# A change to a kernel

A Trainium2 kernel in Tile. Each change is traced through the code before it is run; then its result is given, and at the end why.

## The inputs

From the reference program:

~~~python
kernel_name = 'mk_gnn_resnorm_d1_gnn_r8_62d724'
~~~

The reference program's inputs, by name, type and shape:

~~~text
x: float32 [8192, 256]
src: int32 [131072]
dst: int32 [131072]
edge_attr_64: float32 [131072, 64]
L0_gnn_w_e: float32 [64, 256]
L0_gnn_b_e: float32 [256]
L0_gnn_w1: float32 [256, 256]
L0_gnn_b1: float32 [256]
L0_gnn_w2: float32 [256, 256]
L0_gnn_b2: float32 [256]
L0_gnn_bn1_g: float32 [256]
L0_gnn_bn1_b: float32 [256]
L0_gnn_in_w: float32 [768, 256]
L0_gnn_in_b: float32 [768]
L0_gnn_out_w: float32 [256, 256]
L0_gnn_out_b: float32 [256]
L0_gnn_bn2_g: float32 [256]
L0_gnn_bn2_b: float32 [256]
L0_gnn_m_w1: float32 [256, 512]
L0_gnn_m_b1: float32 [512]
L0_gnn_m_w2: float32 [512, 256]
L0_gnn_m_b2: float32 [256]
L0_gnn_bn3_g: float32 [256]
L0_gnn_bn3_b: float32 [256]
~~~

## The kernel

This version passes the check below.

~~~python
from contextlib import ExitStack
import concourse.bass as bass
import concourse.tile as tile
from concourse import mybir
from concourse.bass import ds
from concourse.masks import make_identity
from concourse._compat import with_exitstack
FP = mybir.dt.float32
I32 = mybir.dt.int32
AF = mybir.ActivationFunctionType
ALU = mybir.AluOpType
AX = mybir.AxisListType
PSUM = bass.MemoryType.PSUM
DRAM = bass.MemoryType.DRAM
PE = mybir.EngineType.PE
P = 128
N, C, E, ED, H, NPG = 8192, 256, 131072, 64, 4, 32
DH = C // H
KC = C // P
BE = 1024
NB = E // BE
NH = 4
WN = P // NH
TJ = BE // NH // P
TB = NH * TJ
QR = 32
EQ = P // QR
NPB = N // NB
WB = 160
WL = 48
CH = 512
NCH = N // CH
BPC = NB // NCH
TN = CH // P
GT = P // NPG
NX = 20
ND = 2
NV = 26
TAIL = 104
SPLIT = 122
AGG_ROWS = N + 2 * P
AHEAD = 10.0
LATE = 12.0
TAIL_LATE = 10.6
TE = 1
RS = 1.0 / (1.0 + 1e-5) ** 0.5
LN_EPS = 1e-5
REST = -1.0
PAUSE = -2.0
def slack(b):
    p = min(max(0.5, b / NB), (b + 1) / NB) if b < NB // 2 else max(min(0.5, (b + 1) / NB), b / NB)
    return min(WL, -8 * (-(2 + 2 * WL * (p * (1 - p)) ** 0.5) // 8))
SLACK = [int(slack(b)) for b in range(NB)]
def first_node(b):
    return b * NPB - SLACK[b]
def window(b):
    return NPB + 2 * SLACK[b]
VECS = ["b1", "b2", "bn1_g", "bn1_b", "in_b", "out_b", "bn2_g", "bn2_b", "m_b1", "m_b2", "bn3_g", "bn3_b"]
@with_exitstack
def gnn_kernel(ctx: ExitStack, tc: tile.TileContext, x, src, dst, edge_attr, w, out):
    nc = tc.nc
    const = ctx.enter_context(tc.tile_pool(name="const", bufs=1))
    dram = ctx.enter_context(tc.tile_pool(name="dram", bufs=1, space=DRAM))
    srcd = const.tile([P, ND * NH, TJ], I32, name="srcd")
    for b in range(ND):
        for m in range(EQ):
            (nc.sync, nc.scalar)[m % 2].dma_start(
                srcd[m * QR : (m + 1) * QR, b * NH : (b + 1) * NH, :],
                src[b * BE : (b + 1) * BE].rearrange("(g j r m) -> m r g j", j=TJ, r=QR, m=EQ)[m],
            )
    ident = const.tile([P, P], FP, name="ident")
    make_identity(nc, ident)
    iota_n = const.tile([P, WB], FP, name="iota_n")
    nc.gpsimd.iota(iota_n, pattern=[[1, WB]], base=0, channel_multiplier=0, allow_small_or_imprecise_dtypes=True)
    iota_p = const.tile([P, 1], FP, name="iota_p")
    nc.gpsimd.iota(iota_p, pattern=[[0, 1]], base=0, channel_multiplier=1, allow_small_or_imprecise_dtypes=True)
    eps_t = const.tile([P, 1], FP, name="eps_t")
    nc.vector.memset(eps_t, LN_EPS)
    sel = const.tile([P, P], FP, name="sel")
    nc.vector.memset(sel, 0.0)
    for h in range(2):
        nc.vector.memset(sel[h * ED : h * ED + 1, :], 1.0)
    xb = dram.tile([N, C], FP, name="xb")
    agg = dram.tile([AGG_ROWS, C], FP, name="agg")
    srci = const.tile([P, NB, TB], I32, name="srci")
    rel = const.tile([P, NB, TB], FP, name="rel")
    wrow = const.tile([P, NB], FP, name="wrow")
    width = const.tile([1, 1], I32, name="width")
    we = const.tile([P, C], FP, name="we")
    be = const.tile([P, C], FP, name="be")
    w1 = const.tile([P, KC, C], FP, name="w1")
    w2 = const.tile([P, KC, C], FP, name="w2")
    mw1 = const.tile([P, KC, 2 * C], FP, name="mw1")
    mw2 = const.tile([P, 2 * KC, C], FP, name="mw2")
    inT = const.tile([P, KC, 3 * C], FP, name="inT")
    outT = const.tile([P, KC, C], FP, name="outT")
    nrows = sum(w[v].shape[0] // P for v in VECS)
    vec = const.tile([P, nrows], FP, name="vec")
    col = {}
    r = 0
    for v in VECS:
        n = w[v].shape[0] // P
        col[v] = (r, n)
        r += n
    def v_(name, i=0, n=1):
        return vec[:, col[name][0] + i : col[name][0] + i + n]
    bd = const.tile([P, TN, H, GT, NPG], FP, name="bd")
    s1 = const.tile([P, KC], FP, name="s1")
    s2 = const.tile([P, KC], FP, name="s2")
    s3 = const.tile([P, KC], FP, name="s3")
    s12 = const.tile([P, KC], FP, name="s12")
    cA = const.tile([P, KC], FP, name="cA")
    c3 = const.tile([P, KC], FP, name="c3")
    diag = const.tile([P, KC, P], FP, name="diag")
    c3row = const.tile([P, C], FP, name="c3row")
    fast = ExitStack()
    epool = fast.enter_context(tc.tile_pool(name="edge", bufs=1))
    npool = fast.enter_context(tc.tile_pool(name="node", bufs=1))
    pps = fast.enter_context(tc.tile_pool(name="fast_ps", bufs=1, space=PSUM))
    def bank():
        return pps.tile([P, CH], FP, name="at", tag="at", bufs=3)
    def bank2():
        return pps.tile([P, 2, CH], FP, name="pe", tag="pe", bufs=2)
    xs_of, fetches, marks, mark_at = {}, [], [], [0.0, 0]
    def matmul(ps, *args, **kw):
        ins = nc.tensor.matmul(ps, *args, **kw).ins
        if marks and marks[-1][1] is ps.tensor:
            marks.pop()
        marks.append([mark_at[0], ps.tensor, ins])
    def begin(t, spread=0.0):
        new = marks[mark_at[1] :]
        for i, mark in enumerate(new):
            mark[0] += spread * (i + 1) / len(new)
        mark_at[:] = [t, len(marks)]
    def hold_fetches():
        i = 0
        for n, fetch in enumerate(fetches):
            if n:
                tc.add_manual_dep(
                    fetch, fetches[n - 1].name,
                    mybir.DependencyInfo(mybir.DependencyClass.NoSync, mybir.DependencyReason.DATA), reason="in order",
                )
            while i < len(marks) and marks[i][0] <= n * 1.254 - AHEAD:
                i += 1
            if i:
                tc.add_manual_dep(
                    fetch, marks[i - 1][2].name,
                    mybir.DependencyInfo(mybir.DependencyClass.Sync, mybir.DependencyReason.DATA), reason="hold",
                )
    def gather(b):
        xs = epool.tile([P, NH, TJ, C], FP, name="xs", tag="xs", bufs=4)
        for h in range(NH):
            for j in range(TJ):
                idx = srcd[:, b * NH + h, j : j + 1] if b < ND else srci[:, b, h * TJ + j : h * TJ + j + 1]
                fetches.append(
                    nc.gpsimd.indirect_dma_start(
                        out=xs[:, h, j, :],
                        out_offset=None,
                        in_=x if b < NX else xb[:, :],
                        in_offset=bass.IndirectOffsetOnAxis(ap=idx, axis=0),
                    ).ins
                )
        xs_of[b] = xs
    ea_of = {}
    def load_edges(b):
        ea = ea_of[b] = epool.tile([P, QR + NH * EQ * ED], FP, name="ea", tag="ea", bufs=2)
        for j in range(TJ):
            for i in range(ED // QR):
                p0, c0 = j * ED + i * QR, (1 - i) * QR
                nc.sync.dma_start(
                    ea[p0 : p0 + QR, c0 : c0 + NH * EQ * ED].rearrange("r (g d) -> r g d", g=NH),
                    edge_attr[b * BE : (b + 1) * BE, :].rearrange("(g j r m) d -> j r g (m d)", j=TJ, r=QR, m=EQ)[j],
                )
    gather(0)
    gather(1)
    eaT_of, spots = {}, []
    def between():
        for do in spots:
            do()
    def edge_transpose(b):
        ea = ea_of.pop(b)
        eaT = eaT_of[b] = epool.tile([P, NH * EQ, QR], FP, name="eaT", tag="eaT", bufs=2)
        nc.vector.transpose(eaT, ea[:, QR:].rearrange("p (g d) -> p g d", d=ED)[:, :, :QR])
    pe_of, msg_of, oh_of, pw_of, newest = {}, {}, {}, {}, {}
    def edge_products(b, pairs=range(0, NH, 2)):
        eaT = eaT_of[b].rearrange("p (h m) r -> p h (m r)", h=NH)
        for h in pairs:
            pe = bank2().rearrange("p i (u c) -> p i u c", u=2)
            half = [slice(i * ED, (i + 1) * ED) for i in range(2)]
            if b < NX:
                for i, rows in enumerate(half):
                    matmul(
                        pe[:, i], sel[rows, :], be[rows, None, :].to_broadcast([ED, 2, C]), start=True, stop=False, skip_group_check=True
                    )
            for u in range(2):
                for i, rows in enumerate(half):
                    matmul(
                        pe[:, i, u, :], eaT[rows, h + u], we[rows, :], start=(b >= NX), stop=True, skip_group_check=True
                    )
            pe_of[b, h] = pe
    def next_edges(b):
        if b < NB:
            edge_transpose(b)
        if b + 2 < NB:
            load_edges(b + 2)
    def edge_messages(b, pairs=range(0, NH, 2), of_pair=range(2)):
        xs = xs_of[b]
        if b not in msg_of:
            msg_of[b] = epool.tile([P, NH, TJ, C], FP, name="msg", tag="msg", bufs=3)
        msg = msg_of[b]
        n = 2 if b < NB - 1 else 1
        for h in pairs:
            pe = pe_of[b, h]
            for u in of_pair[::n]:
                hs = slice(h + u, h + u + n)
                for js in [slice(0, TJ)] if n == 2 or h + u < NH - 1 else [slice(j, j + 1) for j in range(TJ)]:
                    nc.vector.tensor_add(
                        msg[:, hs, js].rearrange("p u i c -> p i u c"), pe[:, js, u : u + n, :],
                        xs[:, hs, js].rearrange("p u i c -> p i u c"),
                    )
                    nc.scalar.activation(msg[:, hs, js], msg[:, hs, js], AF.Relu)
        between()
    def edge_hot(b):
        oh = oh_of[b] = epool.tile([P, TB, WN], FP, name="oh", tag="oh", bufs=2)
        for t0 in range(0, TB, TB // 2):
            ts = slice(t0, t0 + TB // 2)
            nc.vector.tensor_tensor(
                oh[:, ts],
                iota_n[:, None, :WN].to_broadcast([P, TB // 2, WN]),
                rel[:, b, ts, None].to_broadcast([P, TB // 2, WN]),
                ALU.is_equal,
            )
    def group_sums(pw, i, b, turns):
        for h, j in turns:
            matmul(
                pw[h * WN : (h + 1) * WN, i, :], oh_of[b][:, h * TJ + j, :], msg_of[b][:, h, j, :],
                start=(j == 0), stop=(j == TJ - 1), skip_group_check=True,
            )
    def some_sums(b, turns):
        if b not in pw_of:
            pw_of[b] = pps.tile([P, 2, C], FP, name="pw", tag="pw", bufs=1)
        group_sums(pw_of[b], 0, b, turns)
    def edge_sums(blocks):
        n = len(blocks)
        pw = pw_of.pop(blocks[0], None)
        if pw is None:
            pw = pps.tile([P, 2, C], FP, name="pw", tag="pw", bufs=1)
            for i, b in enumerate(blocks):
                group_sums(pw, i, b, [(h, j) for j in range(TJ) for h in range(NH)])
        ws = epool.tile([P, 2, C], FP, name="ws", tag="ws", bufs=2)
        newest["ws"] = nc.scalar.copy(ws[:, :n], pw[:, :n]).ins
        oh2 = epool.tile([P, 2, WB], FP, name="oh2", tag="oh2")
        for i, b in enumerate(blocks):
            wn = window(b)
            nc.vector.tensor_scalar(oh2[:, i, :wn], iota_n[:, :wn], wrow[:, b : b + 1], None, ALU.is_equal)
        return blocks, ws, oh2
    def edge_place(blocks, ws, oh2):
        l2 = pps.tile([P, KC, C], FP, name="l2", tag="pw", bufs=1)
        last = len(blocks) - 1
        n = first_node(blocks[0])
        for i, b in enumerate(blocks):
            at, wn = first_node(b) - n, window(b)
            for k in range(KC):
                matmul(
                    l2[:, k, at : at + wn], ws[:, i, k * P : (k + 1) * P], oh2[:, i, :wn],
                    start=(i == 0 and k == 0), stop=(i == last), skip_group_check=True,
                )
        end = max(first_node(b) + window(b) for b in blocks)
        for c in range(max(n, 0) // CH, (min(end, N) - 1) // CH + 1):
            assert chunk[c]["v"]
            a, z = max(n, c * CH), min(end, (c + 1) * CH)
            xT = chunk[c]["xT"][:, :, a - c * CH : z - c * CH]
            newest["xT"] = nc.vector.tensor_add(xT, l2[:, :, a - n : z - n], xT).ins
    chunk = [{} for _ in range(NCH)]
    stated = [True]
    def load_nodes(n0, st, pool):
        xn = st["xn"] = pool.tile([P, TN, C], FP, name="xn", tag="xn", bufs=4)
        nc.sync.dma_start(xn, x[ds(n0, CH), :].rearrange("(t p) c -> p t c", p=P))
    with tc.tile_pool(name="setup", bufs=1) as sp:
        srci_r = npool.tile([P, BE], I32, name="srci_r", tag="y")
        nc.sync.dma_start(srci_r, src.rearrange("(s e) -> s e", s=NB))
        load_edges(0)
        dsti_r = npool.tile([P, BE], I32, name="dsti_r", tag="h1")
        for h in range(2):
            nc.sync.dma_start(we[h * ED : (h + 1) * ED, :], w["w_e"])
        load_edges(1)
        nc.sync.dma_start(be, w["b_e"][None, :].to_broadcast([P, C]))
        nc.sync.dma_start(dsti_r, dst.rearrange("(s e) -> s e", s=NB))
        in_r = npool.tile([P, 3 * KC, C], FP, name="in_r", tag="m1")
        out_r = npool.tile([P, KC, C], FP, name="out_r", tag="vn")
        vec_r = npool.tile([nrows, P], FP, name="vec_r", tag="pr")
        for v in VECS:
            r, n = col[v]
            nc.sync.dma_start(vec_r[r : r + n, :], w[v].rearrange("(r p) -> r p", p=P))
        nc.sync.dma_start(in_r, w["in_w"].rearrange("(o p) c -> p o c", p=P))
        load_nodes(0, chunk[0], npool)
        nc.sync.dma_start(out_r, w["out_w"].rearrange("(o p) c -> p o c", p=P))
        load_nodes(CH, chunk[1], npool)
        srcf = npool.tile([P, NH * TJ, EQ, QR], FP, name="srcf", tag="zT")
        nc.vector.tensor_copy(srcf, srci_r.rearrange("s (t r m) -> s t m r", r=QR, m=EQ))
        for h in range(NH):
            ps = bank()[:, : TJ * NB].rearrange("p (j s) -> p j s", j=TJ)
            for j in range(TJ):
                nc.tensor.transpose(ps[:, j, :], srcf[:, h * TJ + j].rearrange("s m r -> s (m r)"), ident)
            nc.vector.tensor_copy(srci[:, :, h * TJ : (h + 1) * TJ].rearrange("p s j -> p j s"), ps)
        for b in range(2):
            edge_transpose(b)
            load_edges(b + 2)
        edge_products(0)
        next_edges(2)
        edge_messages(0)
        nc.vector.memset(bd, 0.0)
        def turned(rows, cols, no):
            for o in range(no):
                ps = bank()[:, : KC * P].rearrange("p (k n) -> p k n", k=KC)
                for k in range(KC):
                    nc.tensor.transpose(ps[:, k, :], rows[:, o, k * P : (k + 1) * P], ident)
                nc.scalar.copy(cols[:, :, o * P : (o + 1) * P], ps)
        turned(in_r, inT, 3 * KC)
        ps = bank()[:, :nrows]
        nc.tensor.transpose(ps, vec_r, ident[:nrows, :nrows])
        nc.vector.tensor_copy(vec, ps)
        for s, g in ((s1, "bn1_g"), (s2, "bn2_g"), (s3, "bn3_g")):
            nc.vector.tensor_scalar(s, v_(g, 0, KC), RS, None, ALU.mult)
        nc.vector.tensor_add(s12, s1, s2)
        t1 = sp.tile([P, KC], FP, name="t1")
        t2 = sp.tile([P, KC], FP, name="t2")
        nc.vector.tensor_mul(t1, s1, v_("b2", 0, KC))
        nc.vector.tensor_mul(t2, s2, v_("out_b", 0, KC))
        nc.vector.tensor_add(t1, t1, v_("bn1_b", 0, KC))
        nc.vector.tensor_add(t2, t2, v_("bn2_b", 0, KC))
        nc.vector.tensor_add(cA, t1, t2)
        t3 = sp.tile([P, KC], FP, name="t3")
        nc.vector.tensor_mul(t3, s3, v_("m_b2", 0, KC))
        nc.vector.tensor_add(c3, t3, v_("bn3_b", 0, KC))
        turned(out_r, outT, KC)
        dstf = npool.tile([P, NH * TJ, EQ, QR], FP, name="dstf", tag="oT")
        nc.vector.tensor_copy(dstf, dsti_r.rearrange("s (t r m) -> s t m r", r=QR, m=EQ))
        dst3 = dstf.rearrange("s (h j) m r -> s h (j m r)", j=TJ)
        lo = sp.tile([P, NH], FP, name="lo")
        hi = sp.tile([P, NH], FP, name="hi")
        nc.vector.tensor_reduce(lo, dst3, AX.X, ALU.min)
        nc.vector.tensor_reduce(hi, dst3, AX.X, ALU.max)
        for h in range(NH):
            nc.vector.tensor_scalar(dst3[:, h], dst3[:, h], lo[:, h : h + 1], None, ALU.subtract)
        for h in range(NH):
            ps = bank()[:, : TJ * NB].rearrange("p (j s) -> p j s", j=TJ)
            for j in range(TJ):
                nc.tensor.transpose(ps[:, j, :], dstf[:, h * TJ + j].rearrange("s m r -> s (m r)"), ident)
            nc.vector.tensor_copy(rel[:, :, h * TJ : (h + 1) * TJ].rearrange("p s j -> p j s"), ps)
        base = sp.tile([P, 1], FP, name="base")
        top = sp.tile([P, 1], FP, name="top")
        wide_by = sp.tile([P, 1], FP, name="wide_by")
        ups = [b for b in range(1, NB) if SLACK[b] != SLACK[b - 1]]
        assert all(abs(SLACK[b] - SLACK[b - 1]) == 8 for b in ups)
        fell = [b for b in ups if SLACK[b] < SLACK[b - 1]]
        nc.vector.tensor_scalar(wide_by, iota_p, float(ups[0]), None, ALU.is_ge)
        for b in ups[1:]:
            nc.vector.scalar_tensor_tensor(
                wide_by, iota_p, float(b), wide_by, op0=ALU.is_lt if b in fell else ALU.is_ge, op1=ALU.add
            )
        nc.vector.tensor_scalar(wide_by, wide_by, 8.0, float(SLACK[0] - 8 * len(fell)), ALU.mult, ALU.add)
        nc.vector.tensor_scalar(base, iota_p, float(NPB), wide_by, ALU.mult, ALU.subtract)
        nc.vector.tensor_scalar(top, iota_p, float(NPB), wide_by, ALU.mult, ALU.add)
        over = sp.tile([P, 3, NH], FP, name="over")
        nc.vector.tensor_sub(over[:, 0, :], hi, lo)
        nc.vector.tensor_scalar(over[:, 0, :], over[:, 0, :], float(WN - 1), None, ALU.subtract)
        nc.vector.tensor_scalar(lo, lo, base, None, ALU.subtract)
        nc.vector.tensor_scalar(over[:, 1, :], lo, -1.0, None, ALU.mult)
        nc.vector.tensor_scalar(over[:, 2, :], hi, top, float(NPB - 1), ALU.subtract, ALU.subtract)
        worst = sp.tile([P, 1], FP, name="worst")
        nc.vector.tensor_reduce(worst, over.rearrange("p a h -> p (a h)"), AX.X, ALU.max)
        lo2 = npool.tile([P, NH, WN], FP, name="lo2", tag="qk")
        nc.vector.tensor_copy(lo2, lo[:, :, None].to_broadcast([P, NH, WN]))
        iota_w = sp.tile([P, 1], FP, name="iota_w")
        nc.vector.tensor_copy(iota_w, iota_p)
        for h in range(1, NH):
            step = sp.tile([P, 1], FP, name="step", tag="step", bufs=2)
            nc.vector.tensor_scalar(step, iota_p, float(h * WN), float(-WN), ALU.is_ge, ALU.mult)
            nc.vector.tensor_add(iota_w, iota_w, step)
        ps = bank()[:, : 2 * NB].rearrange("p (i s) -> p i s", i=2)
        nc.tensor.transpose(ps[:, 0, :], lo2.rearrange("p h n -> p (h n)"), ident)
        nc.tensor.transpose(ps[:, 1, :], worst.to_broadcast([P, P]), ident)
        nc.vector.tensor_scalar(wrow, ps[:, 0, :], iota_w, None, ALU.add)
        widthf = sp.tile([1, 1], FP, name="widthf")
        nc.vector.tensor_reduce(widthf, ps[0:1, 1, :], AX.X, ALU.max)
        nc.vector.tensor_scalar(widthf, widthf, 0.0, None, ALU.max)
        nc.vector.tensor_copy(width, widthf)
    def attention_front(n0, st, pool, bank):
        if "xn" not in st:
            load_nodes(n0, st, pool)
            yield REST
        xn = st["xn"]
        xT = st["xT"] = pool.tile([P, KC, CH], FP, name="xT", tag="xT", bufs=4)
        hA = st["hA"] = pool.tile([P, KC, CH], FP, name="hA", tag="hA", bufs=4)
        for k in range(KC):
            ps = bank()
            for t in range(TN):
                nc.tensor.transpose(ps[:, t * P : (t + 1) * P], xn[:, t, k * P : (k + 1) * P], ident)
            nc.scalar.copy(xT[:, k, :], ps)
            nc.scalar.activation(
                hA[:, k, :], xT[:, k, :], AF.Identity, scale=s12[:, k : k + 1], bias=cA[:, k : k + 1]
            )
        yield 0.9
        qk = st["qk"] = pool.tile([P, 2 * KC, CH], FP, name="qk", tag="qk")
        for o in range(2 * KC):
            ps = bank()
            for k in range(KC):
                matmul(
                    ps, inT[:, k, o * P : (o + 1) * P], xT[:, k, :], start=(k == 0), stop=(k == KC - 1)
                )
            nc.scalar.activation(qk[:, o, :], ps, AF.Identity, bias=v_("in_b", o))
            st["front"] = o == 2 * KC - 1
            yield 1.7
    def attention_back(st, pool, bank, bank2):
        xT, hA, qk = st["xT"], st["hA"], st["qk"]
        vn = pool.tile([P, TN, C], FP, name="vn", tag="vn")
        for t0 in range(0, TN, 2):
            ps = bank()
            for t in range(t0, t0 + 2):
                for k in range(KC):
                    matmul(
                        ps[:, (t - t0) * C : (t - t0 + 1) * C],
                        xT[:, k, t * P : (t + 1) * P],
                        inT[:, k, 2 * C :],
                        start=(k == 0),
                        stop=(k == KC - 1),
                    )
            nc.vector.tensor_copy(vn[:, t0 : t0 + 2, :].rearrange("p t c -> p (t c)"), ps)
            st["v"] = t0 + 2 == TN
            yield 1.7
        pr = pool.tile([P, TN, H, NPG], FP, name="pr", tag="pr")
        for hh in range(H // 2):
            two = bank2()
            for t in range(TN):
                for s in range(2):
                    a = t * P
                    matmul(
                        two[:, s, a : a + P],
                        qk[s * DH : (s + 1) * DH, hh, a : a + P],
                        qk[s * DH : (s + 1) * DH, KC + hh, a : a + P],
                        start=True,
                        stop=True,
                    )
            two4 = two.rearrange("p s (t k) -> p s t k", t=TN)
            for g in range(GT):
                q = slice(g * NPG, (g + 1) * NPG)
                nc.scalar.copy(pr[q, :, 2 * hh : 2 * hh + 2, :].rearrange("p t s k -> p s t k"), two4[q, :, :, q])
        st["scores"] = True
        yield 1.8
        prf = pr.rearrange("p t h k -> p (t h k)")
        pr3 = pr.rearrange("p t h k -> p (t h) k")
        mx = pool.tile([P, TN * H], FP, name="mx", tag="mx")
        nc.vector.tensor_reduce(mx, pr3, AX.X, ALU.max)
        parts = [slice(a, a + H) for a in range(0, TN * H, H)]
        for q in parts:
            nc.vector.tensor_sub(pr3[:, q], pr3[:, q], mx[:, q, None].to_broadcast([P, H, NPG]))
        nc.scalar.activation(prf, prf, AF.Exp, scale=1.0 / DH**0.5)
        yield PAUSE if stated[0] else 0.0
        sm = pool.tile([P, TN * H], FP, name="sm", tag="sm")
        nc.vector.tensor_reduce(sm, pr3, AX.X, ALU.add)
        nc.vector.reciprocal(sm, sm)
        for q in parts:
            nc.vector.tensor_mul(pr3[:, q], pr3[:, q], sm[:, q, None].to_broadcast([P, H, NPG]))
        for g in range(GT):
            q = slice(g * NPG, (g + 1) * NPG)
            nc.vector.transpose(bd[q, :, :, g, :].rearrange("p t h q -> p (t h) q"), pr3[q])
        yield REST
        oT = pool.tile([P, KC, CH], FP, name="oT", tag="oT")
        for k in range(KC):
            ps = bank()
            for t in range(TN):
                for s in range(2):
                    h = 2 * k + s
                    matmul(
                        ps[s * DH : (s + 1) * DH, t * P : (t + 1) * P],
                        vn[:, t, h * DH : (h + 1) * DH],
                        bd[:, t, h].rearrange("p g q -> p (g q)"),
                        start=True,
                        stop=True,
                    )
            nc.scalar.activation(oT[:, k, :], ps, AF.Identity, bias=v_("in_b", 2 * KC + k))
        yield 1.8
        for o in range(KC):
            ps = bank()
            for k in range(KC):
                matmul(
                    ps, outT[:, k, o * P : (o + 1) * P], oT[:, k, :], start=(k == 0), stop=(k == KC - 1)
                )
            nc.vector.scalar_tensor_tensor(
                hA[:, o, :], ps, s2[:, o : o + 1], hA[:, o, :], op0=ALU.mult, op1=ALU.add
            )
            st["done"] = o == KC - 1
            yield 1.7
    def dense(n0, st, pool, bank, a=0, z=CH, own=("h1", "m1", "zT", "y", "")):
        assert st["done"]
        w, cs = z - a, slice(a, z)
        tiles = [(t // P, min(P, w - t)) for t in range(0, w, P)]
        whole, nt, part = w // P, len(tiles), w / CH
        groups = ([(P, slice(0, whole))] if whole else []) + ([(w % P, slice(whole, nt))] if w % P else [])
        xr = st["xn"][:, a // P : a // P + nt, :]
        tT, hA = st["xT"][:, :, cs], st["hA"][:, :, cs]
        def layer(wt, nk, o, act):
            ps = bank()[:, :w]
            for k in range(nk):
                matmul(
                    ps, wt[:, k, o * P : (o + 1) * P], act[:, k, :], start=(k == 0), stop=(k == nk - 1)
                )
            return ps
        h1 = pool.tile([P, KC, w], FP, name="h1", tag=own[0])
        for o in range(KC):
            newest["relu"] = nc.scalar.activation(h1[:, o, :], layer(w1, KC, o, tT), AF.Relu, bias=v_("b1", o)).ins
            yield 1.7 * part
        for o in range(KC):
            newest["dense"] = nc.vector.scalar_tensor_tensor(
                hA[:, o, :], layer(w2, KC, o, h1), s1[:, o : o + 1], hA[:, o, :], op0=ALU.mult, op1=ALU.add
            ).ins
            yield 1.7 * part
        m1 = pool.tile([P, 2 * KC, w], FP, name="m1", tag=own[1])
        for o in range(2 * KC):
            newest["relu"] = nc.scalar.activation(m1[:, o, :], layer(mw1, KC, o, hA), AF.Relu, bias=v_("m_b1", o)).ins
            yield 1.7 * part
        zT = pool.tile([P, KC, w], FP, name="zT", tag=own[2])
        for o in range(KC):
            nc.scalar.activation(
                zT[:, o, :], hA[:, o, :], AF.Identity, scale=s3[:, o : o + 1], bias=c3[:, o : o + 1]
            )
        y = pool.tile([P, nt, C], FP, name="y", tag=own[3])
        st6 = pool.tile([P, TN, 6], FP, name="st", tag="st" + own[4])
        mv = pool.tile([P, TN, 2], FP, name="mv", tag="mv" + own[4])
        for o in range(KC):
            newest["dense"] = nc.vector.tensor_add(zT[:, o, :], layer(mw2, 2 * KC, o, m1), zT[:, o, :]).ins
            yield 3.4 * part
        for t2 in range(0, nt, 2):
            n2 = min(2, nt - t2)
            ps = bank()[:, : n2 * C].rearrange("p (t c) -> p t c", t=n2)
            for t, wt in tiles[t2 : t2 + n2]:
                for k in range(KC):
                    nc.tensor.transpose(
                        ps[:wt, t - t2, k * P : (k + 1) * P], zT[:, k, t * P : t * P + wt], ident
                    )
            for wt, ts in groups:
                lo, hi = max(ts.start, t2), min(ts.stop, t2 + n2)
                if lo < hi:
                    nc.vector.tensor_add(y[:wt, lo:hi, :], ps[:wt, lo - t2 : hi - t2, :], xr[:wt, lo:hi, :])
        for t, wt in tiles:
            nc.vector.bn_stats(st6[:wt, t, :], y[:wt, t, :])
            nc.vector.bn_aggr(mv[:wt, t, :], st6[:wt, t, :])
        rstd = pool.tile([P, TN], FP, name="rstd", tag="rstd" + own[4])
        for wt, ts in groups:
            nc.scalar.activation(rstd[:wt, ts], mv[:wt, ts, 1], AF.Sqrt, bias=eps_t[:wt])
        st["dense"] = z == CH
        yield 0.9 * part
        for wt, ts in groups:
            nc.vector.reciprocal(rstd[:wt, ts], rstd[:wt, ts])
        for t, wt in tiles:
            nc.vector.tensor_scalar(
                y[:wt, t, :], y[:wt, t, :], mv[:wt, t, 0:1], rstd[:wt, t : t + 1], ALU.subtract, ALU.mult
            )
        for wt, ts in groups:
            n = wt * (ts.stop - ts.start)
            nc.sync.dma_start(
                out[ds(n0 + a + ts.start * P, n), :].rearrange("(t p) c -> p t c", p=wt), y[:wt, ts, :]
            )
        yield 0.0
    def dense_rows(n0, st, pool, bank, a, own=("h1", "m1", "zT", "y", ""), ahead=False):
        assert st["done"]
        cs = slice(a, a + P)
        xT, hA = st["xT"][:, :, cs], st["hA"][:, :, cs]
        y = pool.tile([P, C], FP, name="y", tag=own[3])
        st6 = pool.tile([P, 6], FP, name="st", tag="st" + own[4])
        mv = pool.tile([P, 2], FP, name="mv", tag="mv" + own[4])
        rstd = pool.tile([P, 1], FP, name="rstd", tag="rstd" + own[4])
        xc = pool.tile([P, C], FP, name="xc", tag=own[2])
        nc.vector.tensor_add(xc, st["xn"][:, a // P, :], c3row)
        def sum_of_x():
            ps = bank()[:, :C]
            nc.tensor.matmul(ps, ident, xc, start=True, stop=False, skip_group_check=True)
            return ps
        def layer(wt, nk, outs, act):
            ps = [bank()[:, :P] for _ in outs]
            for k in range(nk):
                for i, o in enumerate(outs):
                    nc.tensor.matmul(
                        ps[i], wt[:, k, o * P : (o + 1) * P], act[:, k, :], start=(k == 0), stop=(k == nk - 1)
                    )
            return zip(outs, ps)
        if ahead:
            out_ps = sum_of_x()
            yield 0.45
        h1 = pool.tile([P, KC, P], FP, name="h1", tag=own[0])
        for o in range(KC):
            for _, ps in layer(w1, KC, [o], xT):
                newest["relu"] = nc.scalar.activation(h1[:, o, :], ps, AF.Relu, bias=v_("b1", o)).ins
            yield 0.45
        for o, ps in layer(w2, KC, range(KC), h1):
            newest["dense"] = nc.vector.scalar_tensor_tensor(
                hA[:, o, :], ps, s1[:, o : o + 1], hA[:, o, :], op0=ALU.mult, op1=ALU.add
            ).ins
        yield 0.9
        m1 = pool.tile([P, 2 * KC, P], FP, name="m1", tag=own[1])
        for o0 in range(0, 2 * KC, 2):
            for o, ps in layer(mw1, KC, range(o0, o0 + 2), hA):
                newest["relu"] = nc.scalar.activation(m1[:, o, :], ps, AF.Relu, bias=v_("m_b1", o)).ins
            yield 0.9
        if not ahead:
            out_ps = sum_of_x()
            yield 0.45
        for k in range(KC):
            nc.tensor.matmul(
                out_ps[:, k * P : (k + 1) * P], hA[:, k, :], diag[:, k, :], start=False, stop=False,
                skip_group_check=True,
            )
        yield 0.45
        for k in range(2 * KC):
            nc.tensor.matmul(
                out_ps, m1[:, k, :], mw2[:, k, :], start=False, stop=(k == 2 * KC - 1), skip_group_check=True
            )
            if k == KC - 1:
                yield 0.9
        nc.vector.bn_stats(st6, out_ps)
        nc.vector.bn_aggr(mv, st6)
        nc.scalar.activation(rstd, mv[:, 1:2], AF.Sqrt, bias=eps_t)
        yield 0.9
        nc.vector.reciprocal(rstd, rstd)
        nc.vector.tensor_scalar(y, out_ps, mv[:, 0:1], rstd, ALU.subtract, ALU.mult)
        nc.sync.dma_start(out[ds(n0 + a, P), :], y)
        yield 0.0
    xp_of = {}
    steps = [[("m1", 0, 2), ("y", 2, 1)], [("h1", 3, 1), ("zT", 4, 1)], [("m1", 5, 2), ("y", 7, 1)],
             [("h1", 8, 1), ("zT", 9, 1)], [("m1", 10, 2), ("y", 12, 1)], [("h1", 13, 1), ("zT", 14, 1)],
             [("y", 15, 1)]]
    def rows(ap, c, n):
        return ap[c * CH : (c + n) * CH, :].rearrange("(p t) c -> p t c", p=P)
    def copy_load(i):
        for tag, c, n in steps[i] if i < len(steps) else []:
            xp = xp_of[c] = npool.tile([P, n * TN, C], FP, name="xp", tag=tag)
            nc.sync.dma_start(xp, rows(x, c, n))
    def copy_stream(i):
        for _, c, n in steps[i] if 0 <= i < len(steps) else []:
            xp = xp_of[c]
            for r in range(n * TN):
                nc.vector.tensor_add(xp[:, r, :], xp[:, r, :], be)
                if r == n * TN - 1:
                    nc.sync.dma_start(rows(xb, c, n), xp)
                    xp_of.pop(c)
                yield
    copying = [iter(())]
    def copy_some(n=1):
        for _ in range(n):
            next(copying[0], None)
    class Work:
        def __init__(self, n):
            self.streams = [[] for _ in range(n)]
            self.rest, self.turn, self.owed = [0] * n, 0, 0.0
            self.at, self.placed_at = [0.0] * n, 0.0
        def add(self, stream, ready, gen):
            self.streams[stream].append((ready, gen))
        def may(self, i):
            s = self.streams[i]
            return s and not self.rest[i] and s[0][0]()
        def run(self, us):
            self.owed += us
            n = len(self.streams)
            self.rest = [max(r - 1, 0) for r in self.rest]
            while self.owed > 0:
                turns = [i % n for i in range(self.turn, self.turn + n)]
                i = next((i for i in turns if self.may(i)), None)
                if i is None:
                    break
                t = next(self.streams[i][0][1], None)
                if t is None:
                    self.streams[i].pop(0)
                elif t in (REST, PAUSE):
                    self.rest[i] = 2 if t == REST else 1
                else:
                    self.owed -= t
                    self.turn = (i + 1) % n
                    if t > 0:
                        between()
            self.owed = min(self.owed, 2.0)
        def step(self, t, until):
            n = len(self.streams)
            for i in [k % n for k in range(self.turn, self.turn + n)]:
                while self.streams[i] and self.streams[i][0][0]() and t >= self.at[i]:
                    d = next(self.streams[i][0][1], None)
                    if d is None:
                        self.streams[i].pop(0)
                        self.at[i] = max(self.at[i], self.placed_at)
                    elif d == REST:
                        self.at[i] = t + 6.0
                    elif d > 0:
                        t += d
                        self.at[i], self.turn = t + 0.5, (i + 1) % n
                        return t
            later = [a for a, q in zip(self.at, self.streams) if q and q[0][0]() and a > t]
            return min([until, *later])
        def finish(self):
            while any(self.streams):
                self.run(1e9)
    BACK, FRONT, DENSE, DENSE2 = range(4)
    work = Work(4)
    PER = 5.1
    PER_X = 4.2
    OTHER = ("vn", "qk", "oT", "pr", "o")
    placed = -1
    with tc.manual_schedule(engines={PE}):
        def last_of(c, z=CH):
            return max(b for b in range(NB) if first_node(b) < c * CH + z)
        def summed(c, z=CH):
            last = last_of(c, z)
            return lambda: placed >= last and chunk[c].get("done") and not xp_of and b > 2
        for c in range(NCH):
            st, before, same = chunk[c], chunk[c - 1], chunk[c - 4]
            front = attention_front(c * CH, st, npool, bank)
            if c < 2:
                next(front)
            work.add(
                FRONT,
                lambda c=c, b=before, s=same: (c < 1 or b.get("scores"))
                and (c < 4 or s.get("dense")),
                front,
            )
            work.add(BACK, lambda s=st: s.get("front"), attention_back(st, npool, bank, bank2))
            if c < NCH - 2:
                work.add(DENSE, summed(c), dense(c * CH, st, npool, bank))
        def banks_of_last():
            one = bank2()
            yield one[:, 0]
            yield bank()
            yield bank()
            two = bank2()
            yield bank()
            yield two[:, 0]
            yield two[:, 1]
            yield one[:, 1]
            yield bank()
            yield bank()
        last_banks = banks_of_last()
        for i, c, a, z in (
            (DENSE2, NCH - 2, 0, CH // 2), (DENSE, NCH - 2, CH // 2, CH), (DENSE2, NCH - 1, 0, P),
            (DENSE, NCH - 1, P, 2 * P), (DENSE2, NCH - 1, 2 * P, 3 * P), (DENSE, NCH - 1, 3 * P, CH),
        ):
            own = [OTHER] if i == DENSE2 else []
            if c < NCH - 1:
                d = dense(c * CH, chunk[c], npool, bank, a, z, *own)
            elif z < CH:
                d = dense_rows(c * CH, chunk[c], npool, bank, a, *own)
            else:
                d = last_part = dense_rows(c * CH, chunk[c], npool, lambda: next(last_banks), a, ahead=True)
            ready = summed(c, z)
            if i == DENSE2:
                ready = lambda r=ready: r() and chunk[NCH - 1].get("done")
            work.add(i, ready, d)
        spots.append(copy_some)
        early = ExitStack()
        early.enter_context(tc.manual_schedule(engines={mybir.EngineType.DVE, mybir.EngineType.Activation}))
        sums, waiting = None, []
        b = 0
        while b < TAIL:
            if b == NV:
                early.close()
                stated[0] = False
            blocks, per = range(b, b + 2), 2 * (PER_X if b < NX else PER)
            begin(10.035 * b + max(LATE, min(22.0 + (b > 8) * 4, 46.0 - b)), 20.07)
            copying[0] = copy_stream(b // 2 - 1)
            for i in blocks:
                if i + 2 < NB:
                    gather(i + 2)
                if 4 <= i < 8:
                    wt, name = ((w1, "w1"), (w2, "w2"), (mw1, "m_w1"), (mw2, "m_w2"))[i - 4]
                    nc.sync.dma_start(wt, w[name].rearrange("(k p) m -> p k m", p=P))
            if b == 12:
                ps = bank()[:, : 2 * C].rearrange("p (i c) -> p i c", i=2)
                for i, cols in enumerate((s3, c3)):
                    for k in range(KC):
                        nc.tensor.transpose(
                            ps[:, i, k * P : (k + 1) * P], cols[:, k : k + 1].to_broadcast([P, P]), ident
                        )
                nc.vector.tensor_mul(mw2, mw2, ps[:, 0, None, :].to_broadcast([P, 2 * KC, C]))
                nc.vector.tensor_copy(c3row, ps[:, 1, :])
                for k in range(KC):
                    nc.vector.tensor_scalar(diag[:, k], ident, s3[:, k : k + 1], None, ALU.mult)
            if b:
                edge_products(b)
                edge_messages(b)
                next_edges(b + 2)
            if waiting:
                sums = edge_sums(waiting)
            waiting = list(blocks)
            if not stated[0]:
                work.run(0.35 * per)
            edge_products(b + 1)
            edge_messages(b + 1)
            next_edges(b + 3)
            if stated[0]:
                for i in blocks:
                    edge_hot(i)
                    copy_some(2)
            work.run((0.3 if stated[0] else 0.1) * per)
            copy_load(b // 2)
            if sums:
                edge_place(*sums)
                placed, sums = sums[0][-1], None
            work.run(0.2 * per)
            if not stated[0]:
                for i in blocks:
                    edge_hot(i)
            work.run((0.5 if stated[0] else 0.35) * per)
            copy_some(4 * TN)
            b += 2
        came = [7.9 + 10.035 * (i + 1) for i in range(NB)]
        t, l, s = came[b - 2] + 20, b - 2, b - 2
        p, m = [b, 0], [b, 0]
        added = dict((i, came[i] + 2.0) for i in range(b))
        half, summed_at, bank_free = {}, {}, t
        last_sums = [(h, j) for h in range(NH) for j in range(TJ)]
        work.at = [t] * len(work.streams)
        begin(0.0, 20.07)
        def onward(at):
            last = 0 if at[0] < SPLIT else NH - 1 if at is m and at[0] == NB - 1 else 1
            at[:] = [at[0] + 1, 0] if at[1] == last else [at[0], at[1] + 1]
        while l < NB:
            begin(t - TAIL_LATE)
            times = [1e9] * 4
            if l < s:
                times[0] = summed_at[l] + (1.5 if l < SPLIT else 0.7)
            elif s < m[0]:
                times[1] = max(added[s] + 1.2, bank_free)
                if s == NB - 1:
                    times[1] = max(came[s] + (0.9 if s in pw_of else -0.6), bank_free)
            if p[0] < min(SPLIT, NB):
                if m[0] == p[0]:
                    times[2] = added[p[0] - 1]
            elif p[0] < NB and (p[0] - 1, p[1]) < tuple(m):
                times[2] = half.get((p[0] - 1, p[1]), added[p[0] - 1])
            if (m[0], m[1] // 2 if m[0] == NB - 1 else m[1]) < tuple(p):
                times[3] = came[m[0]]
                if m[0] == NB - 1:
                    times[3] -= 2.5 * (NH - 1 - m[1]) + 0.7
                elif m[0] >= SPLIT and not m[1]:
                    times[3] -= 2.5
            if t >= times[0]:
                edge_place(*sums)
                placed = l
                t += 0.75 if l < SPLIT else 0.6
                bank_free = work.placed_at = t + 0.7
                l += 1
            elif t >= times[1]:
                if s < NB - 1:
                    sums = edge_sums([s])
                    summed_at[s] = t = t + 1.2
                    s += 1
                elif s not in pw_of:
                    some_sums(s, last_sums[:-1])
                    t += 0.8
                    next(last_part)
                    t += 0.45
                else:
                    some_sums(s, last_sums[-1:])
                    sums = edge_sums([s])
                    summed_at[s] = t = t + 0.5
                    s += 1
            elif t >= times[3]:
                with ExitStack() as behind:
                    for i, ins in newest.items():
                        if i in ("ws", "xT") or SPLIT <= m[0] and (m[0] < NB - 1 or (i == "dense") == (m[1] == NH - 1)):
                            behind.enter_context(tc.issue_after(ins))
                    if m[0] == NB - 1:
                        edge_messages(m[0], (m[1] // 2 * 2,), [m[1] % 2])
                    else:
                        edge_messages(m[0], (2 * m[1],) if m[0] >= SPLIT else range(0, NH, 2))
                if m[0] < SPLIT:
                    added[m[0]] = max(t, came[m[0]], added[m[0] - 1] + 0.5) + 2.0
                else:
                    half[tuple(m)] = added[m[0]] = max(t, times[3]) + 1.3
                onward(m)
            elif t >= times[2]:
                i, k = p
                if not k and i + 2 < NB:
                    gather(i + 2)
                edge_products(i, (2 * k,) if i >= SPLIT else range(0, NH, 2))
                if k or i < SPLIT:
                    next_edges(i + 2)
                if not k:
                    edge_hot(i)
                t += 1.0 if i >= SPLIT else 2.1
                onward(p)
            else:
                t = work.step(t, min(times))
        work.finish()
    hold_fetches()
    fast.close()
    wide = nc.values_load(width[0:1, 0:1])
    with tc.If(wide > 0):
        with tc.tile_pool(name="gen", bufs=1) as pool, tc.tile_pool(name="gen_ps", bufs=1, space=PSUM) as ps_pool:
            iota_g = pool.tile([P, P], FP, name="iota_g")
            nc.vector.tensor_copy(iota_g, iota_n[:, :P])
            before = pool.tile([P, P], FP, name="before")
            nc.vector.tensor_scalar(before, iota_g, iota_p, None, ALU.is_lt)
            spare = pool.tile([P, 1], FP, name="spare")
            nc.vector.tensor_scalar(spare, iota_p, float(AGG_ROWS - P), None, ALU.add)
            zeros = pool.tile([P, C], FP, name="zeros")
            nc.vector.memset(zeros, 0.0)
            nc.sync.dma_start(
                agg.rearrange("(p r) c -> p r c", p=P), zeros[:, None, :].to_broadcast([P, AGG_ROWS // P, C])
            )
            with tc.For_i(0, E, P * TE) as e0:
                ea = pool.tile([P, TE, ED], FP, name="gea")
                nc.sync.dma_start(ea, edge_attr[ds(e0, P * TE), :].rearrange("(p j) d -> p j d", j=TE))
                si = pool.tile([P, TE], I32, name="gsi")
                nc.sync.dma_start(si, src[ds(e0, P * TE)].rearrange("(p j) -> p j", j=TE))
                di = pool.tile([P, TE], I32, name="gdi")
                nc.sync.dma_start(di, dst[ds(e0, P * TE)].rearrange("(p j) -> p j", j=TE))
                df = pool.tile([P, TE], FP, name="gdf")
                nc.vector.tensor_copy(df, di)
                xs = pool.tile([P, TE, C], FP, name="gxs")
                for j in range(TE):
                    nc.gpsimd.indirect_dma_start(
                        out=xs[:, j, :],
                        out_offset=None,
                        in_=xb[:, :],
                        in_offset=bass.IndirectOffsetOnAxis(ap=si[:, j : j + 1], axis=0),
                    )
                for j in range(TE):
                    tp = ps_pool.tile([ED, P], FP, name="gtp", bufs=1)
                    nc.tensor.transpose(tp, ea[:, j, :], ident)
                    et = pool.tile([ED, P], FP, name="get", bufs=2)
                    nc.scalar.copy(et, tp)
                    pe = ps_pool.tile([P, C], FP, name="gpe", bufs=2)
                    nc.tensor.matmul(pe, et, we[:ED, :], start=True, stop=True)
                    msg = pool.tile([P, C], FP, name="gmsg", bufs=2)
                    nc.vector.tensor_add(msg, pe, xs[:, j, :])
                    nc.scalar.activation(msg, msg, AF.Relu)
                    d = df[:, j : j + 1]
                    pt = ps_pool.tile([P, P], FP, name="gpt", bufs=1)
                    nc.tensor.transpose(pt, d.to_broadcast([P, P]), ident)
                    same = pool.tile([P, P], FP, name="gsame", bufs=2)
                    nc.vector.tensor_scalar(same, pt, d, None, ALU.is_equal)
                    pw = ps_pool.tile([P, C], FP, name="gpw", bufs=2)
                    nc.tensor.matmul(pw, same, msg, start=True, stop=True)
                    ws = pool.tile([P, C], FP, name="gws", bufs=2)
                    nc.vector.tensor_copy(ws, pw)
                    dup = pool.tile([P, 4], FP, name="gdup", bufs=2)
                    scr = pool.tile([P, P], FP, name="gscr", bufs=2)
                    nc.vector.scalar_tensor_tensor(
                        scr, same, 1.0, before, op0=ALU.mult, op1=ALU.mult, accum_out=dup[:, 0:1]
                    )
                    nc.vector.tensor_scalar(dup[:, 1:2], dup[:, 0:1], 0.0, None, ALU.is_gt)
                    nc.vector.tensor_sub(dup[:, 2:3], spare, d)
                    nc.vector.tensor_mul(dup[:, 3:4], dup[:, 1:2], dup[:, 2:3])
                    wi = pool.tile([P, 1], I32, name="gwi", bufs=2)
                    nc.vector.tensor_add(wi, dup[:, 3:4], d)
                    nc.gpsimd.indirect_dma_start(
                        out=agg[:, :],
                        out_offset=bass.IndirectOffsetOnAxis(ap=wi[:, :1], axis=0),
                        in_=ws,
                        in_offset=None,
                        compute_op=ALU.add,
                    )
        with tc.tile_pool(name="gfin", bufs=1) as pool, tc.tile_pool(name="gfin_ps", bufs=1, space=PSUM) as ps_pool:
            def gbank():
                return ps_pool.tile([P, CH], FP, name="gat", tag="gat", bufs=4)
            def gbank2():
                return ps_pool.tile([P, 2, CH], FP, name="gat2", tag="gat2", bufs=2)
            with tc.For_i(0, N, CH) as n0:
                st = {}
                for _ in attention_front(n0, st, pool, gbank):
                    pass
                for _ in attention_back(st, pool, gbank, gbank2):
                    pass
                tn = pool.tile([P, TN, C], FP, name="tn")
                nc.sync.dma_start(tn, agg[ds(n0, CH), :].rearrange("(t p) c -> p t c", p=P))
                for k in range(KC):
                    ps = gbank()
                    for t in range(TN):
                        nc.tensor.transpose(ps[:, t * P : (t + 1) * P], tn[:, t, k * P : (k + 1) * P], ident)
                    nc.vector.tensor_add(st["xT"][:, k, :], ps, st["xT"][:, k, :])
                for _ in dense(n0, st, pool, gbank):
                    pass
_WEIGHTS = ["w_e", "b_e", "w1", "b1", "w2", "b2", "bn1_g", "bn1_b", "in_w", "in_b", "out_w", "out_b",
            "bn2_g", "bn2_b", "m_w1", "m_b1", "m_w2", "m_b2", "bn3_g", "bn3_b"]
_INS = ["x", "src", "dst", "edge_attr_64"] + [f"L0_gnn_{n}" for n in _WEIGHTS]
def kernel(**inputs):
    import numpy as _np
    import concourse.bacc as _bacc
    from concourse.bass_utils import run_bass_kernel_spmd as _run
    nc = _bacc.Bacc("TRN2", target_bir_lowering=False, num_devices=1)
    arrays, args = {}, {}
    for name in _INS:
        a = _np.ascontiguousarray(inputs[name])
        arrays[f"in_{name}_dram"] = a
        args[name] = nc.dram_tensor(
            f"in_{name}_dram", a.shape, mybir.dt.from_np(a.dtype), kind="ExternalInput"
        ).ap()
    out = nc.dram_tensor("out_0_dram", (N, C), FP, kind="ExternalOutput").ap()
    with tile.TileContext(nc) as tc:
        gnn_kernel(
            tc, args["x"], args["src"], args["dst"], args["edge_attr_64"],
            {n: args[f"L0_gnn_{n}"] for n in _WEIGHTS}, out,
        )
    r = _run(nc, [arrays], core_ids=[0])
    return r.results[0]["out_0_dram"]
~~~

## The check

Each version is built for the chip and then run in the instruction-level simulator with its race detector on. The run must end, and the outputs must be finite and agree with the reference within bounds. A version can fail by a data race, a semaphore race, a deadlock, NaN or inf, wrong values, a read of memory that it has not written, or a refusal by the build. The simulator fills memory that was never written with NaN and refuses most reads of bytes that still belong to an earlier tile. Tile gives a tile its slot at its first write; tiles of one tag take their slots in the order in which the code first writes them, while other ready work may be reordered; a deadlock over slots is found when the kernel is built.

## Change 1, to the kernel above

~~~diff
--- before.py
+++ after.py
@@ -430,31 +430,27 @@
             st["v"] = t0 + 2 == TN
             yield 1.7
         pr = pool.tile([P, TN, H, NPG], FP, name="pr", tag="pr")
-        for hh in range(H // 2):
-            two = bank2()
-            for t in range(TN):
-                for s in range(2):
-                    a = t * P
-                    matmul(
-                        two[:, s, a : a + P],
-                        qk[s * DH : (s + 1) * DH, hh, a : a + P],
-                        qk[s * DH : (s + 1) * DH, KC + hh, a : a + P],
-                        start=True,
-                        stop=True,
-                    )
-            two4 = two.rearrange("p s (t k) -> p s t k", t=TN)
-            for g in range(GT):
-                q = slice(g * NPG, (g + 1) * NPG)
-                nc.scalar.copy(pr[q, :, 2 * hh : 2 * hh + 2, :].rearrange("p t s k -> p s t k"), two4[q, :, :, q])
+        sc = bank().rearrange("p (t h k) -> p t h k", t=TN, h=H)
+        for t in range(TN):
+            for hh in range(H // 2):
+                for g in range(GT):
+                    q, n = slice(g * NPG, (g + 1) * NPG), slice(t * P + g * NPG, t * P + (g + 1) * NPG)
+                    for s in range(2):
+                        rows = slice(s * DH, (s + 1) * DH)
+                        matmul(
+                            sc[q, t, 2 * hh + s, :], qk[rows, hh, n], qk[rows, KC + hh, n],
+                            start=True, stop=True, skip_group_check=True,
+                        )
         st["scores"] = True
         yield 1.8
         prf = pr.rearrange("p t h k -> p (t h k)")
         pr3 = pr.rearrange("p t h k -> p (t h) k")
+        sc3 = sc.rearrange("p t h k -> p (t h) k")
         mx = pool.tile([P, TN * H], FP, name="mx", tag="mx")
-        nc.vector.tensor_reduce(mx, pr3, AX.X, ALU.max)
+        nc.vector.tensor_reduce(mx, sc3, AX.X, ALU.max)
         parts = [slice(a, a + H) for a in range(0, TN * H, H)]
         for q in parts:
-            nc.vector.tensor_sub(pr3[:, q], pr3[:, q], mx[:, q, None].to_broadcast([P, H, NPG]))
+            nc.vector.tensor_sub(pr3[:, q], sc3[:, q], mx[:, q, None].to_broadcast([P, H, NPG]))
         nc.scalar.activation(prf, prf, AF.Exp, scale=1.0 / DH**0.5)
         yield PAUSE if stated[0] else 0.0
         sm = pool.tile([P, TN * H], FP, name="sm", tag="sm")
~~~

### Trace

1. The diff has two hunks, both in `attention_back`.
- Hunk 1 removes the two `bank2()` tiles (`two`, tag `pe`, two banks each), the 128×128 score matmuls and the `nc.scalar.copy` of the diagonal blocks into `pr`. It adds one `bank()` tile `sc` (tag `at`, bufs=3, or `gat` in the general path), viewed as [128, 4, 4, 32], written by 32×32 matmuls with `skip_group_check=True`.
- Hunk 2 adds the view `sc3` and moves the input of `tensor_reduce` (max) and of `tensor_sub` from `pr3` (SBUF) to `sc3` (PSUM). `pr3` is now first written by `tensor_sub`.

2. Shapes. TN = 4, H = 4, NPG = 32, so t·h·k = 512 = CH fp32 = 2 KiB, one bank. DH = 64, GT = 4, KC = 2. Each matmul has lhsT `qk[rows, hh, n]` of [64, 32], rhs `qk[rows, KC + hh, n]` of [64, 32], and output `sc[q, t, 2 * hh + s, :]` of [32, 32]. The shapes agree: K = 64, M = 32, N = 32.

3. The loop by hand, as SBUF start partition → PSUM partitions, columns, where the column offset is t·128 + (2hh+s)·32.
- t=0, hh=0, g=0, s=0: rows 0–63 → partitions 0–31, columns 0–31.
- t=0, hh=0, g=0, s=1: rows 64–127 → partitions 0–31, columns 32–63.
- t=0, hh=0, g=1, s=0: rows 0–63 → partitions 32–63, columns 0–31.
- t=2, hh=1, g=2, s=1: rows 64–127, n = 320–351 → partitions 64–95, columns 352–383.
- t=3, hh=1, g=3, s=1: n = 480–511 → partitions 96–127, columns 480–511.

That is 64 matmuls of 32×32, which is 128×512 elements, each written once.

4. Are the tile positions legal? The Trainium skill, "TensorE: Matmul & The Clock Gate", states that the row position follows the operands' SBUF start partition and the column position follows the output's PSUM start partition, at 0, 32, 64 or 96. Here the row is 0 or 64 and the column is 32g. Both operands start on the same partition. Output start 96 is in that list, and `group_sums` writes `pw[h * WN : (h + 1) * WN, i, :]` with h=3 at partition 96 as well. No printed line gives the build a ground to refuse the operands.

5. Do the written-bits spoil the values? Every matmul has `start=True, stop=True`. A start clears the bits of the bank on its quadrant, leaves the data alone, and overwrites its own columns. No matmul in `sc` accumulates, so cleared bits have no effect on earlier blocks. Executed one after another, the values are right.

6. Is the arithmetic the same? The old code copied `two4[q, :, :, q]`: query rows g·32.., key columns g·32.. of node tile t, head 2hh+s. The new matmul computes q-features of nodes `n` against k-features of the same nodes `n`, head rows s·64 of chunk hh, which is that same block, stored at index (t, 2hh+s) as `pr` was. The layouts match.

7. Can two of the new matmuls hit one bank × quadrant together? In step 3 the innermost loop is `for s in range(2)`. Trips s=0 and s=1 are neighbours on TensorE. They use row tile 0 and row tile 64, and both write partitions `q` of the single tile `sc`, which is one bank and one quadrant, at different columns. The Trainium skill, "PSUM — Partial Sum Buffer", states that different row tiles cannot access the same bank at the same time and that software must synchronise them. It also reports a measured collision error for two TensorE writes from different row tiles into one bank × quadrant at four or more fp32 columns; these have 32. A different address within the bank × quadrant does not avoid it.

8. Does anything separate the pair? TensorE matmuls start and end in program order, but matmuls on distinct row groups overlap, starting a few nanoseconds apart. Tile gives two TensorE instructions queue order only and puts no semaphore between them, so order of issue does not keep the writes apart across row tiles. The `matmul` wrapper only records marks. `skip_group_check=True` names the accumulation-group check, and no printed line adds a dependency between s=0 and s=1.

The passing code shows the separation that was removed: `two[:, s, a : a + P]` with `two` of [128, 2, 512] put s=0 in one bank and s=1 in the next. `edge_products` does likewise with `pe[:, i, u, :]` for rows i·64. The oT matmuls `ps[s * DH : (s + 1) * DH, ...]` share a bank but differ by column tile, with full 128-row operands. The new loop has 32 such adjacent pairs per chunk, the first in chunk 0, on every schedule. This is a PSUM bank conflict between unordered writes.

9. The moved reads. `nc.vector.tensor_reduce(mx, sc3, AX.X, ALU.max)` reads fp32 PSUM on VectorE, all 512 columns of which step 3 shows as written. `tensor_sub(pr3[:, q], sc3[:, q], mx[...])` has one PSUM tensor input and one SBUF input, within the limit of one. `parts` are 0–3, 4–7, 8–11 and 12–15, covering all 16 (t h) rows, so `pr` is fully written before `activation(prf, prf, AF.Exp ...)`. Tile orders the TensorE writes before the VectorE reads through the tile `sc`, so these reads are sound.

10. Waits lost with the removed copies. The ScalarE copies carried the wait of `pr`'s first write on the slot of tag `pr` (bufs=1, shared with `vec_r` and the `y` of `OTHER`). That wait moves to the first `tensor_sub`, and Tile still generates it. The `DENSE2` users start only after `chunk[NCH - 1].get("done")`, so the order within the tag is unchanged.

11. Slots of tag `at`. `sc` now holds one of three slots across `yield 1.8`, until the last `tensor_sub`. In the gap, `work.run` may trace FRONT and DENSE steps that take other `at` slots, each freed by its own ScalarE or VectorE reader. For b < NV, DVE and ScalarE follow the stated order. The reads of `sc3` are then traced at BACK's next turn, possibly after `edge_messages` adds.

A cycle needs a DVE instruction traced before `tensor_reduce` that depends on a tile needing `sc`'s slot. The other two slots keep turning, since their readers are traced straight after their writers. The `dense` step that takes two banks for `y` frees each with its own `tensor_add`. The allocator's slot choice is not printed; with slots drawn from the free pool no cycle follows. A deadlock at build is possible but not shown. `st["scores"] = True` still follows the last read of `qk`. PSUM use stays at 3 + 4 + 1 banks.

12. Weighing. Values, coverage and operand legality hold (steps 2–6 and 9). The slot deadlock of step 11 is only possible, though it would come first, at build. The conflict of steps 7–8 is present on every schedule: adjacent matmuls from row tiles 0 and 64 write the same bank and quadrant of `sc` with no semaphore between them. The version is expected to fail in the race detector on a PSUM bank conflict, at the first score pair of chunk 0.

Verdict before the run: it fails with a data race (chance of passing: 17 in 100).

### Result

The version failed with a data race.

~~~text
PsumBankConflict: PSUM bank conflict (core 0): PE WRITE(at_676) and the earlier PE WRITE(at_676) both use PSUM bank 0, partitions 0-31, and nothing orders them: the earlier instruction is PE instruction #132 and engine PE is only synchronized with PE instructions through #99. PSUM collision: two Tensor Engine matmuls from different row tiles (stationary operands at SBUF partitions 0 and 64, tiling mode 64x32) write the same PSUM bank quadrant (partitions 0-31 and 0-31) without ordering. The PE array runs different row tiles of one tiling mode concurrently; on trn2 this is NRT error 1004 (PSUM_COLLISION) at 4 or more fp32 columns per matmul and silently wrong sums at 1-2 columns.
Prior Instruction I-677 :  PE Matmult wait:S[Activation_49]>=24 out=[dt.float32@at_676_set:[[512, 32], [1, 32]]] in=[dt.float32@qk_504_set+1024:[[2048, 64], [1, 32]], dt.float32@qk_504_set:[[2048, 64], [1, 32]]] start_tensor_calc=True stop_tensor_calc=True tile_size=(64, 32) tile_position=(0, 0) 
Current Instruction I-678 :  PE Matmult out=[dt.float32@at_676_set+32:[[512, 32], [1, 32]]] in=[dt.float32@qk_504_set+132096:[[2048, 64], [1, 32]], dt.float32@qk_504_set+131072:[[2048, 64], [1, 32]]] start_tensor_calc=True stop_tensor_calc=True tile_size=(64, 32) tile_position=(64, 0) 
~~~

## Trying a fix

Steps 7 and 8 found this fault. I-677 (stationary at SBUF partition 0) and I-678 (partition 64) are the `s=0` and `s=1` trips on `at_676`, bank 0, partitions 0-31. The repair must give each `s` its own bank, as `two[:, s]` did.

~~~diff
--- before.py
+++ after.py
@@ -431,5 +431,5 @@
             yield 1.7
         pr = pool.tile([P, TN, H, NPG], FP, name="pr", tag="pr")
-        sc = bank().rearrange("p (t h k) -> p t h k", t=TN, h=H)
+        sc = bank2()[:, :, : 2 * TN * NPG].rearrange("p s (m k) -> p s m k", k=NPG)
         for t in range(TN):
             for hh in range(H // 2):
@@ -439,17 +439,18 @@
                         rows = slice(s * DH, (s + 1) * DH)
                         matmul(
-                            sc[q, t, 2 * hh + s, :], qk[rows, hh, n], qk[rows, KC + hh, n],
+                            sc[q, s, 2 * t + hh, :], qk[rows, hh, n], qk[rows, KC + hh, n],
                             start=True, stop=True, skip_group_check=True,
                         )
+        prf = pr.rearrange("p t h k -> p (t h k)")
+        pr3 = pr.rearrange("p t h k -> p (t h) k")
+        prs = pr3.rearrange("p (m s) k -> p s m k", s=2)
+        mx = pool.tile([P, TN * H], FP, name="mx", tag="mx")
+        mxs = mx.rearrange("p (m s) -> p s m", s=2)
+        for s in range(2):
+            nc.vector.tensor_reduce(mxs[:, s], sc[:, s], AX.X, ALU.max)
+            nc.vector.tensor_sub(prs[:, s], sc[:, s], mxs[:, s, :, None].to_broadcast([P, 2 * TN, NPG]))
         st["scores"] = True
         yield 1.8
-        prf = pr.rearrange("p t h k -> p (t h k)")
-        pr3 = pr.rearrange("p t h k -> p (t h) k")
-        sc3 = sc.rearrange("p t h k -> p (t h) k")
-        mx = pool.tile([P, TN * H], FP, name="mx", tag="mx")
-        nc.vector.tensor_reduce(mx, sc3, AX.X, ALU.max)
         parts = [slice(a, a + H) for a in range(0, TN * H, H)]
-        for q in parts:
-            nc.vector.tensor_sub(pr3[:, q], sc3[:, q], mx[:, q, None].to_broadcast([P, H, NPG]))
         nc.scalar.activation(prf, prf, AF.Exp, scale=1.0 / DH**0.5)
         yield PAUSE if stated[0] else 0.0
~~~

Row tile 0 writes only the first bank of `sc` and row tile 64 only the second. Each bank holds 8 blocks of 32, or 256 columns, and `2 * (2 * t + hh) + s` restores the old head index in `pr`. Tag `pe` has two slots, so the reads move before `yield 1.8` and no later tile waits on an untraced reader. The remaining risks are the strided outputs and the shifted fetch holds; both look small. Chance of passing: 85 in 100.

The patched version passed the check.

The run confirms that the patched version builds and passes; it was not run on a chip. The patch cures the fault: each bank of `sc` now receives writes from one row tile. A bank for each `s` was one repair and not the only one, although the try says "must": a wait between the two writes would order them as well. It gives up the single-bank tile, taking a two-bank `pe` slot, and the chance to trace other work between the scores and their reads. Moving those reads before `yield 1.8` was not tested alone, so its need is not proven.

## Why change 1 failed

The rule that decides the case is in the Trainium skill, "PSUM — Partial Sum Buffer": different row tiles may not access one bank at the same time, and software must synchronise them. Before the change, `two[:, s, a : a + P]` protected these lines although `s` alternated there too, since each `s` had its own bank. A chip would be harmed as well: error 1004 at four or more fp32 columns, and these matmuls have 32 (not run on a chip).

The trace in hindsight. Step 7 decided it, and step 8 found nothing that orders the pair. One claim in step 1 is false: the diff has one hunk, not two, since it prints a single `@@` header. Step 11 rested on the unprinted slot choice. Its deadlock did not occur, since the failing version was built and ran as far as the race; the patched version reads `sc` before `yield 1.8`, so its pass says nothing of a slot held across that yield. Step 4's legality claim is settled for the build.

To carry over. When a change packs small matmuls into one PSUM tile, list for all matmuls with no wait between them, neighbours first, the SBUF start partition of the operands and the bank and quadrant written. Different row tiles of one tiling mode writing the same bank and quadrant conflict when nothing orders them, even at disjoint columns; separate banks, or a wait or an explicit drain between them, are cures.
